# A change to a kernel

A Trainium2 kernel in raw Bass for eight cores. Each change is traced through the code before it is run; then its result is given, and at the end why.

## The inputs

From the reference program:

~~~python
kernel_name = 'mk_macaron_d1_jaxref_r4_82e7c3'
_drawn_inputs = setup_inputs
def setup_inputs(seed: int=0):
    np.random.seed(seed)
    _w = jnp.asarray
    def _L0_attn_setup():
        import jax, jax.numpy as jnp
        import numpy as np
        B, L, E, H = (1, 1024, 256, 16)
        D = E // H
        EPS = 1e-06
        key = jax.random.key(seed)
        k1, k2, k3 = jax.random.split(key, 3)
        x = jax.random.normal(k1, (B, L, E), dtype=jnp.float32)
        qkv_w = jax.random.normal(k2, (E, 3 * E), dtype=jnp.float32) / np.sqrt(E)
        qkv_b = jnp.zeros((3 * E,), dtype=jnp.float32)
        out_w = jax.random.normal(k3, (E, E), dtype=jnp.float32) / np.sqrt(E)
        out_b = jnp.zeros((E,), dtype=jnp.float32)
        return {'x': x, 'qkv_w': qkv_w, 'qkv_b': qkv_b, 'out_w': out_w, 'out_b': out_b}
    _L0_attn_in = _L0_attn_setup()
    def _L0_ffn_setup():
        import jax, jax.numpy as jnp
        import numpy as np
        DIM = 256
        HIDDEN = 768
        SCALE = 1.0 / 127.0
        def _dequant(w_int, dtype):
            return w_int.astype(dtype) * jnp.asarray(SCALE, dtype)
        key = jax.random.key(seed)
        k_x, k_g, k_u, k_d = jax.random.split(key, 4)
        x = jax.random.normal(k_x, (4, 512, DIM), dtype=jnp.float32)
        w_gate = jax.random.randint(k_g, (HIDDEN, DIM), -127, 128, dtype=jnp.int32)
        w_up = jax.random.randint(k_u, (HIDDEN, DIM), -127, 128, dtype=jnp.int32)
        w_down = jax.random.randint(k_d, (DIM, HIDDEN), -127, 128, dtype=jnp.int32)
        return {'x': x, 'w_gate': w_gate, 'w_up': w_up, 'w_down': w_down}
    _L0_ffn_in = _L0_ffn_setup()
    _d = {'L0_attn_x': _L0_attn_in['x'], 'L0_attn_qkv_w': _L0_attn_in['qkv_w'], 'L0_attn_qkv_b': _L0_attn_in['qkv_b'], 'L0_attn_out_w': _L0_attn_in['out_w'], 'L0_attn_out_b': _L0_attn_in['out_b'], 'L0_ffn_w_gate': _L0_ffn_in['w_gate'], 'L0_ffn_w_up': _L0_ffn_in['w_up'], 'L0_ffn_w_down': _L0_ffn_in['w_down']}
    _x0 = _d['L0_attn_x']
    _d['L0_attn_x'] = jax.random.normal(jax.random.fold_in(jax.random.key(seed), 1), (8, 1024, 256), dtype=_x0.dtype)
    del _x0
    return _d
def setup_inputs(seed=0):
    import zlib
    import numpy as np
    out = dict(_drawn_inputs(seed))
    spreads = {'L0_attn_qkv_b': (0.0, 2.0), 'L0_attn_out_b': (0.0, 2.0)}
    factors = {'L0_attn_qkv_w': 24.792, 'L0_attn_out_w': 8.0}
    for name, (base, spread) in spreads.items():
        noise = np.random.default_rng([zlib.crc32(name.encode()), seed]).standard_normal(out[name].shape)
        drawn = base * np.exp(spread * noise) if base else spread * noise
        out[name] = jnp.asarray(drawn.astype(out[name].dtype))
    for name, factor in factors.items():
        out[name] = (out[name] * factor).astype(out[name].dtype)
    return out
~~~

## The kernel

This version passes the check below. Parts that the changes do not touch are left out, as marked.

~~~python
from contextlib import ExitStack
import concourse.bass as bass
from concourse import mybir
FP32 = mybir.dt.float32
FP16 = mybir.dt.float16
I32 = mybir.dt.int32
ALU = mybir.AluOpType
ACT = mybir.ActivationFunctionType
AX = mybir.AxisListType
CORES = 8
P = 128
L, E, H = 1024, 256, 16
D = E // H
F = 768
HALF = L // 2
T = HALF // P
PAIR = 2 * P
SUB = P // 2
GROUP = 32
KE = E // P
KF = F // P
# ... lines 22 to 28 left out
LIMITS = ((128.0, 0.0), (128.0, 0.0), (128.0, 0.0), (16.0, 2.0 ** -6), (16.0, 2.0 ** -6), (4096.0, 0.0))
NL = len(LIMITS)
GATE, UP = 0, 1
# ... lines 32 to 43 stand in the diff
N_LN = 6
N_GU = 2 * NS
N_DN = 8
N_CH = 2 * T
N_SUB = 2 * N_CH
N_PROJ = 8
N_VP = 4
def build(nc, x, w_gate, w_up, w_down, w_qkv, b_cols, b_v, w_out, b_out, out):
    x_t = x.rearrange("(h t p) e -> h p t e", h=2, p=P)
    out_t = out.rearrange("(h t p) e -> h p t e", h=2, p=P)
    with ExitStack() as ctx:
        def sb(name, shape, dt=FP32):
            return ctx.enter_context(nc.sbuf_tensor(name, shape, dt))
        def sem(name):
            return ctx.enter_context(nc.semaphore(name))
        ps = ctx.enter_context(nc.psum_tensor("ps", [P, 8, 512], FP32))
# ... lines 60 to 66 left out
        bqk_up = sb("bqk_up", [P, 4])
        bv = sb("bv", [P, E])
        bo = sb("bo", [P, E])
        ident = sb("ident", [P, P])
# ... lines 71 to 82 left out
        ones = sb("ones", [P, HALF])
# ... lines 84 to 98 left out
        within = sb("within", [1, 2 * NL])
        use_split = sb("use_split", [1, 1], I32)
        spare_act = sb("spare_act", [P, 1])
# ... lines 102 to 108 stand in the diff
        mean2 = sb("mean2", [P, T])
        gap = sb("gap", [P, T])
# ... lines 111 to 115 left out
        silu = sb("silu", [P, 2, HALF])
        hT = sb("hT", [P, 2, KF, HALF])
        h32 = sb("h32", [P, 2, HALF])
# ... lines 119 to 131 stand in the diff
        no_state = sb("no_state", [P, GROUP])
        den = sb("den", [P, T, GROUP])
        den_tok = sb("den_tok", [P, T, GROUP])
        rden_tok = sb("rden_tok", [P, T, H])
# ... lines 136 to 141 stand in the diff
        oT16 = oT[:, :, :].bitcast(FP16).rearrange("p k (s n) -> p k s n", s=2)
        gate_up_loaded = [[sem(f"w_{name}_loaded_{i}") for i in range(2)] for name in ("gate", "up")]
# ... lines 144 to 150 left out
        consts_ready = sem("consts_ready")
# ... lines 152 to 168 left out
        xn_ready = sem("xn_ready")
# ... lines 170 to 174 left out
        silu_done = sem("silu_done")
        h_done = sem("h_done")
# ... lines 177 to 179 left out
        res_done = sem("res_done")
        xb_done = sem("xb_done")
        proj_done = sem("proj_done")
        relu_done = sem("relu_done")
        min_done = sem("min_done")
        elu_done = sem("elu_done")
        kq_done = sem("kq_done")
        vp_done = sem("vp_done")
        v_done = sem("v_done")
        kt_done = sem("kt_done")
        ktok_done = sem("ktok_done")
        qz_done = sem("qz_done")
        kcum_done = sem("kcum_done")
        z_done = sem("z_done")
        den_done = sem("den_done")
        den_copied = sem("den_copied")
        rden_ready = sem("rden_ready")
        s_done = sem("s_done")
        masked = sem("masked")
# ... lines 199 to 212 left out
        res2_done = sem("res2_done")
# ... lines 214 to 221 left out
        def v_pair(keys, t, f, g):
            return v_tok[keys, t, f * 8 + 2 * g:f * 8 + 2 * g + 2, 0:D]
        def v_padded(keys, t, h):
            flat = v_tok[keys, t].rearrange("p h d -> p (h d)")
            at = 2 * D * h - D * (h % 2)
            return flat[:, at:at + 2 * D]
# ... lines 228 to 263 left out
        def _(pool):
            nc.gpsimd.memset(zeros16[:, :], 0.0).then_inc(zeros_ready, 1)
            nc.gpsimd.memset(minus_half[:, :], -0.5)
# ... lines 267 to 289 stand in the diff
                        s = n % NS
                        pool.wait_ge(h_hi_done, b * N_GU + (n + 1))
                        nc.gpsimd.tensor_tensor(hT16[:, s // KF, s % KF, 1, :], h32[:, n % 2, :],
                                                hT16[:, s // KF, s % KF, 0, :], ALU.subtract).then_inc(h_lo_done, 1)
            def lo_of_o(split, b, n):
                if split:
                    tok = slice(n % T * P, n % T * P + P)
                    pool.wait_ge(o_hi_done, b * N_CH + (n + 1))
                    nc.gpsimd.tensor_tensor(oT16[:, :, 1, tok], o32[:, :, tok], oT16[:, :, 0, tok],
                                            ALU.subtract).then_inc(o_lo_done, 1)
            def program(split, b):
                ln = b * N_LN
                pow_rstd(ln + 1)
                lo_of_h(split, b, (0,))
# ... lines 304 to 326 stand in the diff
                lo_of_h(split, b, range(18, 2 * NS - 1))
            program(True, 0)
            again_unless_within(pool, program)
        @block.scalar
        def _(act):
            def float16_of(j, i):
# ... lines 333 to 335 left out
                nc.scalar.activation(w16[:, :, cols], w[:, :, cols].bitcast(I32), ACT.Copy).then_inc(ready, 1)
# ... lines 337 to 340 left out
            def copy_xt(split, h, at):
                for i in range(2):
                    tok = slice(i * PAIR, i * PAIR + PAIR)
                    dst = xT16[:, h, :, 0, tok] if split else xT[:, h, :, tok]
                    act.wait_ge(xt_done, 2 * (at - 1) + i + 1)
                    nc.scalar.activation(dst, ps[:, XT_BANK[(at - 1) % N_LN] + i, :].rearrange("p (k n) -> p k n", k=KE),
                                         ACT.Copy).then_inc(xt_copied, 1)
            def gate(split, b, steps):
                for n in steps:
                    s = n % NS
                    act.wait_ge(gate_done, b * N_GU + (n + 1))
                    act.wait_ge(h_done, b * N_GU + (n - 1 + 2))
                    nc.scalar.activation(silu[:, n % 2, :], ps[:, GATE, :], ACT.Silu,
                                         scale=W_SCALE / XN_UP).then_inc(silu_done, 1)
                    if split:
# ... lines 356 to 365 stand in the diff
                        nc.scalar.activation(elu_m[:, 0, :], src, ACT.Relu, bias=minus_bqk[:, j:j + 1],
                                             scale=-c_att).then_inc(relu_done, 1)
                    else:
                        act.wait_ge(min_done, b * 4 + (2 * h + j // 2 + 1))
                    nc.scalar.activation(elu_r[:, j % 2, :], src, ACT.Relu, bias=bqk[:, j:j + 1], scale=c_att)
                    if j % 2 == 0:
# ... lines 372 to 386 stand in the diff
                if h:
                    act.wait_ge(state_done, b * 2 + h)
                for a in range(2):
                    for v in range(2):
                        last = nc.scalar.activation(
# ... lines 392 to 394 left out
                last.then_inc(kv_done, 1)
            def copy_den(b, h):
                act.wait_ge(den_done, b * 2 + (h + 1))
                nc.scalar.activation(den[:, :, :], ps[:, DEN, 0:P].rearrange("p (c i) -> p c i", i=GROUP), ACT.Identity,
                                     bias=den_eps[:, 0:1]).then_inc(den_copied, 1)
            def repeat_rden(b, h):
                act.wait_ge(rtok_done, b * 2 + (h + 1))
                nc.scalar.activation(rden_rep[:, :, :],
                                     rden_tok[:, :, :].rearrange("p c h -> p (c h)").unsqueeze(2).broadcast_to([P, T * H, D]),
                                     ACT.Copy).then_inc(rrep_done, 1)
            def copy_rden(split, b, h):
# ... lines 406 to 412 stand in the diff
                    tok = slice(n % T * P, n % T * P + P)
                    act.wait_ge(o_done, b * N_CH + (n + 1))
                    nc.scalar.activation(oT16[:, :, 0, tok], o32[:, :, tok], ACT.Copy).then_inc(o_hi_done, 1)
            def load_table(func):
                nc.scalar.activation(spare_act[:, 0:1], zero[:, 0:1], func)
            def program(split, b):
# ... lines 419 to 422 left out
                gate(split, b, (0, 1, 2))
                if split:
                    hi_of_attention_weights()
                gate(split, b, (3,))
# ... lines 427 to 447 stand in the diff
                copy_den(b, 1)
                repeat_rden(b, 1)
# ... lines 450 to 468 left out
        def _(dve):
# ... lines 470 to 494 left out
            def ln_apply(src, at):
                dve.wait_ge(rstd_ready, at)
                if at > 1:
                    dve.wait_ge(xt_done, 2 * (at - 1))
                for t in range(T):
                    last = nc.vector.tensor_scalar(xn[:, t, :], src[:, t, :], mean[:, t:t + 1],
                                                   rstd[:, t:t + 1], ALU.subtract, ALU.mult)
                    if t % 2:
                        last.then_inc(xn_ready, 1)
# ... lines 504 to 520 left out
            def last_lo_of_h(split, b, n):
                if split:
                    s = n % NS
                    dve.wait_ge(h_hi_done, b * N_GU + (n + 1))
                    dve.wait_ge(h_lo_done, b * N_GU + (n + 2))
                    nc.vector.tensor_tensor(hT16[:, s // KF, s % KF, 1, :], h32[:, n % 2, :],
                                            hT16[:, s // KF, s % KF, 0, :], ALU.subtract).then_inc(h_lo_done, 1)
            def residual(split, b, ffn, h):
                for i in range(2):
                    src = (xr if ffn else xin)[:, h, 2 * i:2 * i + 2, :]
                    dve.wait_ge(dn_done, b * N_DN + (4 * ffn + 2 * h + i + 1))
                    nc.vector.scalar_tensor_tensor(out=xr[:, h, 2 * i:2 * i + 2, :],
                                                   in0=ps[:, DOWN + i, :].rearrange("p (t e) -> p t e", t=2),
                                                   scalar=0.5 * W_SCALE / (H_UP if split else 1.0), in1=src,
# ... lines 535 to 544 stand in the diff
                c_att = 1.0 / (XN_UP * (W_UP if split else 1.0))
# ... lines 546 to 552 stand in the diff
                last.then_inc(v_done, 1)
            def scan(b, h):
                for f in range(KE):
# ... lines 556 to 569 stand in the diff
                if h:
                    first = kv[:, :, :, :, 0:1].rearrange("p f v e m -> p (f v e) m")
# ... lines 572 to 574 left out
                nc.vector.tensor_tensor_scan(state[:, h].rearrange("p f x m -> p (f x m)"),
                                             resume[:, :, :].rearrange("p x m -> p (x m)"),
                                             kv[:, :, :, :, :].rearrange("p f v e m -> p (f v e m)"),
                                             0.0, ALU.mult, ALU.add).then_inc(state_done, 1)
# ... lines 579 to 584 left out
            def normalise(split, b, n):
                tok = slice(n % T * P, n % T * P + P)
                dve.wait_ge(rden_ready, b * 4 + (n // 2 + 1))
                dve.wait_ge(pv_done, b * N_CH + (n // T + 1) * T)
                nc.vector.tensor_tensor(
                    (o32 if split else oT)[:, :, tok].rearrange("p f (a q) -> p a f q", a=2),
                    ps[:, NUM:NUM + 2, n % T * P:n % T * P + P].rearrange("p a (f q) -> p a f q", f=KE),
                    rden[:, n % T].rearrange("p f (a q) -> p a f q", a=2), ALU.mult).then_inc(o_done, 1)
            def attention_residual(split, b, h):
                dve.wait_ge(xb_done, b * 2 + (h + 1))
                for i in range(2):
                    dve.wait_ge(op_done, b * N_VP + (2 * h + i + 1))
# ... lines 597 to 603 stand in the diff
                for q in range(4):
                    rows = slice(GROUP * q, GROUP * q + GROUP)
                    nc.vector.memset(quad[rows, :], float(GROUP * q))
                    nc.vector.memset(quad_sub[rows, :], float(GROUP * (q % 2)))
                dve.wait_ge(index_steps, 1)
                nc.vector.tensor_tensor_scan(iota[:, :], row_ones[:, :], row_ones[:, :], 0.0,
                                             ALU.mult, ALU.add).then_inc(index_steps, 1)
                dve.wait_ge(index_steps, 2)
                nc.vector.transpose(in_quad[:, :], iota[:, 0:GROUP]).then_inc(index_steps, 1)
# ... lines 613 to 631 left out
            def biases(split, b):
# ... lines 633 to 635 left out
                nc.vector.tensor_scalar(bqk_up[:, :], bqk[:, :], XN_UP * (W_UP if split else 1.0), None,
                                        ALU.mult).then_inc(bqk_up_ready, 1)
# ... lines 638 to 644 left out
            def compare_with_limits():
                dve.wait_ge(hits_counted, 1)
# ... lines 647 to 665 stand in the diff
            for i, (most, fewest) in enumerate(LIMITS):
                nc.vector.memset(upper[:, i:i + 1], most)
# ... lines 668 to 677 left out
            def program(split, b):
                ln = b * N_LN
                def step(*ns):
                    for n in ns:
                        gate_times_up(split, b, n)
# ... lines 683 to 709 left out
                residual(split, b, 0, 0)
                own(res_done, b * N_DN + 2 + 2)
                ln_stats(xr[:, 0], ln + 3)
                step(7)
# ... lines 714 to 757 stand in the diff
                own(res2_done, b * 4 + 4)
                ln_stats(xr[:, 1], ln + 6)
                step(16)
                ln_apply(xr[:, 1], ln + 6)
# ... lines 762 to 789 left out
        def _(pe):
            HI, LO = 0, 1
            pairs = ((HI, HI), (HI, LO), (LO, HI))
            def product(dst, terms):
                for i, (stationary, moving) in enumerate(terms):
                    last = nc.tensor.matmul(dst, stationary, moving, start=(i == 0), stop=(i == len(terms) - 1))
                return last
            def keep_clock(bank, count):
                for _ in range(count):
                    nc.tensor.matmul(ps[:, bank, :], zeros16[:, 0:P], zeros16[:, :], start=True, stop=True)
            def transpose_xn(at):
                for i in range(2):
                    pe.wait_ge(xn_ready, 2 * (at - 1) + i + 1)
                    for f in range(KE):
                        for t in (2 * i, 2 * i + 1):
                            col = f * PAIR + (t % 2) * P
                            last = nc.tensor.transpose(ps[:, XT_BANK[(at - 1) % N_LN] + i, col:col + P],
                                                       xn[:, t, f * P:f * P + P], ident[:, :])
                    last.then_inc(xt_done, 1)
            def wait_xt(split, at):
                pe.wait_ge(xt_copied, 2 * at)
                if split:
                    pe.wait_ge(xt_lo_done, 2 * at)
            def gate_up(split, b, n, parts=(0, 1)):
                h, m = divmod(n % NS, KF)
                cols = slice(m * P, m * P + P)
                for j in parts:
# ... lines 817 to 821 left out
                    else:
                        w = (wg, wu)[j]
                        terms = [(w[:, k, cols], xT[:, h, k, :]) for k in range(KE)]
# ... lines 825 to 831 left out
            def down(split, b, *steps):
                for n in steps:
# ... lines 834 to 838 left out
                    for i in range(2):
                        if k == 0:
                            pe.wait_ge(res_done, b * N_DN + (4 * ffn + 2 * h + i - 1 + 2))
                        for t in (2 * i, 2 * i + 1):
                            tok = slice(t * P, t * P + P)
                            dst = ps[:, DOWN + i, (t % 2) * E:(t % 2) * E + E]
                            parts = [hT16[:, h, k, r, tok] for r in (HI, LO)] if split else [hT[:, h, k, tok]]
                            for r, part in enumerate(parts):
                                last = nc.tensor.matmul(dst, part, (wd16 if split else wd)[:, k, :],
                                                        start=(k == 0 and r == 0 and t % 2 == 0), stop=(k == KF - 1),
# ... lines 849 to 869 stand in the diff
                        if split:
                            terms = [(xT16[:, h, k, s, tok], wqkv16[:, k, r, 2 * E:3 * E])
                                     for k in range(KE) for s, r in pairs]
                        else:
                            terms = [(xT[:, h, k, tok], wqkv[:, k, 2 * E:3 * E]) for k in range(KE)]
                        last = product(ps[:, V_BANK[h] + i, (t % 2) * E:(t % 2) * E + E], terms)
                    last.then_inc(vp_done, 1)
            def transpose_k(b, h):
                pe.wait_ge(kq_done, b * N_PROJ + (4 * h + 4 + 2))
                for i in range(2):
                    pe.wait_ge(v_done, b * N_VP + (2 * h + i + 1))
# ... lines 881 to 888 stand in the diff
                    pe.wait_ge(qz_done, b * 8 + (4 * (n // T) + 4))
                if i == 0 and n > 0:
                    pe.wait_ge(masked, b * N_CH + (0, 1, 2, 3, 4, 4, 5, 7)[n])
                if i == 1:
                    pe.wait_ge(s_done, b * 2 * N_CH + (2 * n + 1))
                for f in range(KE):
                    for g in (2 * i, 2 * i + 1):
                        rows = slice(GROUP * g, GROUP * g + GROUP)
# ... lines 897 to 904 stand in the diff
                pe.wait_ge(ktok_done, b * N_VP + (2 * h + 2))
                if h:
                    pe.wait_ge(o_done, b * N_CH + T)
                for c in range(T):
                    for f in range(KE):
                        for g in range(4):
                            rows = slice(GROUP * g, GROUP * g + GROUP)
                            col = f * P + GROUP * g
                            at = (c * KE + f) * GROUP
# ... lines 914 to 920 stand in the diff
                pe.wait_ge(state_done, b * 2 + (h + 1))
                for c in range(T):
                    for f in range(KE):
                        for a in range(2):
                            at = c * P + a * SUB
                            m = 2 * c + a
                            for g in range(4):
                                rows = slice(GROUP * g, GROUP * g + GROUP)
                                if m:
                                    before = state[rows, h, f, :, m - 1]
# ... lines 931 to 937 stand in the diff
                c = n % T
                if c == 0:
                    pe.wait_ge(past_done, b * 2 + (n // T + 1))
                pe.wait_ge(masked, b * N_CH + (n + 1))
                for f in range(KE):
                    col = c * P + f * SUB
                    for v in range(2):
                        for g in range(4):
# ... lines 946 to 978 stand in the diff
                        pe.wait_ge(o_lo_done if split else o_done, b * N_CH + (T * h + t + 1))
                        if split:
                            terms = [(oT16[:, f, s, tok], wo16[:, f, r, :]) for f in range(KE) for s, r in pairs]
                        else:
                            terms = [(oT[:, f, tok], wo[:, f, :]) for f in range(KE)]
                        last = product(ps[:, OUT_BANK[h] + i, (t % 2) * E:(t % 2) * E + E], terms)
                    last.then_inc(op_done, 1)
            def program(split, b):
# ... lines 987 to 1006 left out
                gate_up(split, b, 7)
                gate_up(split, b, 8)
                down(split, b, 6)
# ... lines 1010 to 1078 stand in the diff
                down(split, b, 13)
                output(split, b, 1)
                gate_up(split, b, 15)
# ... lines 1082 to 1133 left out
~~~

## The check

Each version is built for the chip and then run in the instruction-level simulator with its race detector on. The run must end, and the outputs must be finite and agree with the reference within bounds. A version can fail by a data race, a semaphore race, a deadlock, NaN or inf, wrong values, a read of memory that it has not written, or a refusal by the build. The simulator fills memory that was never written with NaN and refuses most reads of bytes that still belong to an earlier tile. The race detector takes semaphore waits and drains, with what follows from them, as order. Queue order serves between TensorE's matmuls and transposes, except in the row-tile case below; on another engine it does not order a compute instruction's write after an earlier compute instruction's read, whatever the distance. It also counts as data races, when nothing orders them, two engines on one PSUM bank and 32-partition quadrant, reads included; two matmuls from different row tiles of one tiling mode into one bank and quadrant; and two Pool instructions in which different Q7 cores both read or both write the same 16 partitions, the cores being counted from each operand's start partition. A wait on an engine's compute instruction covers its earlier compute instructions. Most reads of SBUF or PSUM bytes last written under another tensor's name are refused, padding included.

## Change 1, to the kernel above

~~~diff
--- before.py
+++ after.py
@@ -32,12 +32,12 @@
 DOWN = 2
 SC = 4
 NUM = 6
-XT_BANK = (SC, SC, SC, DOWN, DOWN, SC)
-PROJ_BANK = (GATE, UP, SC, SC + 1)
-SC_BANK = (SC, SC, SC, SC, SC, DOWN, SC, SC)
-DEN = GATE
-V_BANK = (NUM, DOWN)
-OUT_BANK = (DOWN, SC)
+XT_BANK = (SC, SC, SC, DOWN, GATE, SC)
+PROJ_BANK = ((GATE, UP, SC, SC + 1), (GATE, UP, DOWN, DOWN + 1))
+DEN = DOWN
+V_BANK = (NUM, GATE)
+KT_BANK = (NUM, DOWN)
+OUT_BANK = (GATE, SC)
 WARM = (26, 3, 4, 4, 5, 4)
 NS = 2 * KF
 PARTS = (slice(0, 2 * P), slice(2 * P, F))
@@ -102,7 +102,6 @@
         spare = sb("spare", [P, 10])
         xin = sb("xin", [P, 2, T, E])
         xr = sb("xr", [P, 2, T, E])
-        xb = sb("xb", [P, 2, T, E])
         xn = sb("xn", [P, T, E])
         xT = sb("xT", [P, 2, KE, HALF])
         stats = sb("stats", [P, T, 6])
@@ -119,13 +118,10 @@
         elu_m = sb("elu_m", [P, 2, HALF])
         elu_e = sb("elu_e", [P, 2, HALF])
         elu_r = sb("elu_r", [P, 2, HALF])
-        kT = sb("kT", [P, KE, HALF])
-        qT = sb("qT", [P, KE, HALF])
-        qz = sb("qz", [P, KE, 2, HALF])
+        qz = sb("qz", [P, 2, KE, 2, HALF])
         kcum = sb("kcum", [P, 2, KE, HALF])
-        z = sb("z", [P, KE, HALF])
         k_tok = sb("k_tok", [P, T, E])
-        v_tok = sb("v_tok", [P, T, H, 2 * D])
+        v_tok = sb("v_tok", [P, 2 * T, H, 2 * D])
         scores = sb("scores", [P, 3, 2, 2, KE, 2, SUB])
         kv = sb("kv", [P, KE, 2, D, 2 * T])
         state = sb("state", [P, 2, KE, GROUP, 2 * T])
@@ -136,6 +132,9 @@
         rden = sb("rden", [P, T, KE, P])
         oT = sb("oT", [P, KE, HALF])
         o32 = sb("o32", [P, KE, HALF])
+        kT = hT[:, :, 0:KE]
+        qT = hT[:, :, KE:2 * KE]
+        z = hT[:, :, 2 * KE:3 * KE]
         rden_rep = elu_m[:, :, :].rearrange("p j n -> p (j n)").rearrange("p (x d) -> p x d", d=D)
         xT16 = xT[:, :, :, :].bitcast(FP16).rearrange("p h k (s n) -> p h k s n", s=2)
         hT16 = hT[:, :, :, :].bitcast(FP16).rearrange("p h k (s n) -> p h k s n", s=2)
@@ -267,23 +266,25 @@
             nc.gpsimd.memset(den_eps[:, :], DEN_EPS)
             nc.gpsimd.memset(zero[:, :], 0.0).then_inc(consts_ready, 1)
             nc.gpsimd.memset(ones[:, :], 1.0)
-            nc.gpsimd.memset(v_tok[:, :, :, :], 0.0).then_inc(consts_ready, 1)
+            nc.gpsimd.memset(v_tok[:, 0:T], 0.0)
+            nc.gpsimd.memset(v_tok[:, T:2 * T], 0.0).then_inc(consts_ready, 1)
             pool.wait_ge(consts_ready, 1)
             def pow_rstd(at):
                 pool.wait_ge(var_ready, at)
                 nc.gpsimd.tensor_tensor(rstd[:, :], var_eps[:, :], minus_half[:, :], ALU.pow).then_inc(rstd_ready, 1)
             def add_b_out(b, h):
-                pool.wait_ge(res_done, b * N_DN + (2 * h + 2 + 2))
-                nc.gpsimd.tensor_tensor(xb[:, h], xr[:, h], bo[:, :].unsqueeze(1).broadcast_to([P, T, E]),
+                pool.wait_ge(xn_ready, 2 * (b * N_LN + h + 3))
+                nc.gpsimd.tensor_tensor(xr[:, h], xr[:, h], bo[:, :].unsqueeze(1).broadcast_to([P, T, E]),
                                         ALU.add).then_inc(xb_done, 1)
-            def attention_in(b, h):
+            def second_heads(b, h):
                 for f in range(KE):
                     pool.wait_ge(kq_done, b * N_PROJ + (4 * h + f + 1 + 2))
-                    nc.gpsimd.tensor_tensor(qz[:, f, 1, :], qT[:, f, :],
+                    nc.gpsimd.tensor_tensor(qz[:, h, f, 1, :], qT[:, h, f, :],
                                             parity[:, 1:2].broadcast_to([P, HALF]), ALU.mult).then_inc(qz_done, 1)
+            def head_sums(b, h):
                 for f in range(KE):
                     pool.wait_ge(kcum_done, b * 4 + (2 * h + f + 1))
-                    nc.gpsimd.tensor_tensor(z[:, f, :], qT[:, f, :], kcum[:, h, f, :], ALU.mult).then_inc(z_done, 1)
+                    nc.gpsimd.tensor_tensor(z[:, h, f, :], qT[:, h, f, :], kcum[:, h, f, :], ALU.mult).then_inc(z_done, 1)
             def lo_of_h(split, b, steps):
                 if split:
                     for n in steps:
@@ -304,23 +305,20 @@
                 pow_rstd(ln + 2)
                 lo_of_h(split, b, range(1, 7))
                 pow_rstd(ln + 3)
-                lo_of_h(split, b, (7, 8, 9, 10))
-                attention_in(b, 0)
+                lo_of_h(split, b, range(7, 12))
+                second_heads(b, 0)
+                head_sums(b, 0)
+                pow_rstd(ln + 4)
                 add_b_out(b, 0)
-                lo_of_h(split, b, (11,))
-                pow_rstd(ln + 4)
-                lo_of_o(split, b, 0)
-                lo_of_o(split, b, 1)
-                lo_of_o(split, b, 2)
-                lo_of_o(split, b, 3)
-                attention_in(b, 1)
+                for n in range(T):
+                    lo_of_o(split, b, n)
+                second_heads(b, 1)
                 pow_rstd(ln + 5)
+                head_sums(b, 1)
                 add_b_out(b, 1)
                 lo_of_h(split, b, (12, 13))
-                lo_of_o(split, b, 4)
-                lo_of_o(split, b, 5)
-                lo_of_o(split, b, 6)
-                lo_of_o(split, b, 7)
+                for n in range(T, 2 * T):
+                    lo_of_o(split, b, n)
                 lo_of_h(split, b, (14, 15))
                 pow_rstd(ln + 6)
                 lo_of_h(split, b, (16,))
@@ -356,10 +354,10 @@
                         act.wait_ge(h_done, b * N_GU + (n + 1 + 2))
                         nc.scalar.activation(hT16[:, s // KF, s % KF, 0, :], h32[:, n % 2, :],
                                              ACT.Copy).then_inc(h_hi_done, 1)
-            def elu_parts(split, b, h):
+            def elu_parts(split, b, h, js=range(4)):
                 c_att = 1.0 / (XN_UP * (W_UP if split else 1.0))
-                for j in range(4):
-                    src = ps[:, PROJ_BANK[j], :]
+                for j in js:
+                    src = ps[:, PROJ_BANK[h][j], :]
                     act.wait_ge(proj_done, b * N_PROJ + (4 * h + j + 1))
                     act.wait_ge(kq_done, b * N_PROJ + (4 * h + j - 1 + 2))
                     if j % 2 == 0:
@@ -372,15 +370,17 @@
                         act.wait_ge(relu_done, b * 4 + (2 * h + j // 2 + 1))
                     nc.scalar.activation(elu_e[:, j % 2, :], elu_m[:, j % 2, :], ACT.Exp,
                                          scale=c_att if j % 2 else -1.0).then_inc(elu_done, 1)
-                for f in range(KE):
+                for f in js:
+                    if f >= KE:
+                        continue
                     act.wait_ge(kq_done, b * N_PROJ + (4 * h + f + 1 + 2))
-                    nc.scalar.activation(qz[:, f, 0, :], qT[:, f, :], ACT.Copy,
+                    nc.scalar.activation(qz[:, h, f, 0, :], qT[:, h, f, :], ACT.Copy,
                                          scale=parity[:, 0:1]).then_inc(qz_done, 1)
             def copy_k(b, h):
                 for i in range(2):
                     act.wait_ge(kt_done, b * N_VP + (2 * h + i + 1))
                     nc.scalar.activation(k_tok[:, 2 * i:2 * i + 2, :],
-                                         ps[:, V_BANK[h] + i, :].rearrange("p (t e) -> p t e", t=2),
+                                         ps[:, KT_BANK[h] + i, :].rearrange("p (t e) -> p t e", t=2),
                                          ACT.Copy).then_inc(ktok_done, 1)
             def copy_kv(b, h):
                 act.wait_ge(ku_done, b * 2 + (h + 1))
@@ -406,7 +406,7 @@
                 for i in range(2):
                     act.wait_ge(spread_done, b * 4 + (2 * h + i + 1))
                     nc.scalar.activation(rden[:, 2 * i:2 * i + 2],
-                                         ps[:, GATE + i, :].rearrange("p (c f q) -> p c f q", c=2, f=KE),
+                                         ps[:, DEN + i, :].rearrange("p (c f q) -> p c f q", c=2, f=KE),
                                          ACT.Copy, scale=O_UP if split else 1.0).then_inc(rden_ready, 1)
             def hi_of_o(split, b, n):
                 if split:
@@ -427,21 +427,19 @@
                 copy_xt(split, 1, ln + 2)
                 gate(split, b, range(4, 9))
                 copy_xt(split, 0, ln + 3)
-                gate(split, b, (9, 10))
+                gate(split, b, (9, 10, 11))
                 load_table(ACT.Exp)
                 elu_parts(split, b, 0)
-                load_table(ACT.Silu)
-                gate(split, b, (11,))
                 copy_k(b, 0)
                 copy_kv(b, 0)
-                load_table(ACT.Exp)
                 copy_den(b, 0)
+                repeat_rden(b, 0)
                 copy_xt(split, 1, ln + 4)
-                repeat_rden(b, 0)
                 copy_rden(split, b, 0)
+                elu_parts(split, b, 1, (0, 1))
                 for n in range(T):
                     hi_of_o(split, b, n)
-                elu_parts(split, b, 1)
+                elu_parts(split, b, 1, (2, 3))
                 load_table(ACT.Silu)
                 copy_k(b, 1)
                 copy_kv(b, 1)
@@ -535,10 +533,10 @@
                                                    op0=ALU.mult, op1=ALU.add).then_inc(res_done, 1)
             def min_of(b, h, j):
                 dve.wait_ge(proj_done, b * N_PROJ + (4 * h + j + 1))
-                nc.vector.tensor_scalar(elu_m[:, 1, :], ps[:, PROJ_BANK[j], :], bqk_up[:, j:j + 1], 0.0,
+                nc.vector.tensor_scalar(elu_m[:, 1, :], ps[:, PROJ_BANK[h][j], :], bqk_up[:, j:j + 1], 0.0,
                                         ALU.add, ALU.min).then_inc(min_done, 1)
             def q_or_k(b, h, j):
-                dst = (qT, kT)[j // 2][:, j % 2, :]
+                dst = (qT, kT)[j // 2][:, h, j % 2, :]
                 dve.wait_ge(elu_done, b * N_PROJ + (4 * h + j + 1))
                 nc.vector.tensor_tensor(dst, elu_e[:, j % 2, :], elu_r[:, j % 2, :], ALU.add).then_inc(kq_done, 1)
             def v_bank(split, b, h, i):
@@ -546,7 +544,7 @@
                 dve.wait_ge(vp_done, b * N_VP + (2 * h + i + 1))
                 for t in (2 * i, 2 * i + 1):
                     last = nc.vector.scalar_tensor_tensor(
-                        out=v_tok[:, t, :, 0:D],
+                        out=v_tok[:, T * h + t, :, 0:D],
                         in0=ps[:, V_BANK[h] + i, (t % 2) * E:(t % 2) * E + E].rearrange("p (h d) -> p h d", d=D),
                         scalar=c_att, in1=bv[:, :].rearrange("p (h d) -> p h d", d=D),
                         op0=ALU.mult, op1=ALU.add)
@@ -556,14 +554,14 @@
                     dve.wait_ge(kq_done, b * N_PROJ + (4 * h + 2 + f + 1 + 2))
                     if h:
                         dve.wait_ge(kcum_done, b * 4 + (f + 1))
-                    nc.vector.tensor_tensor_scan(kcum[:, h, f, :], ones[:, :], kT[:, f, :],
+                    nc.vector.tensor_tensor_scan(kcum[:, h, f, :], ones[:, :], kT[:, h, f, :],
                                                  kcum[:, 0, f, HALF - 1:HALF] if h else 0.0,
                                                  ALU.mult, ALU.add).then_inc(kcum_done, 1)
             def mask(b, n):
                 dve.wait_ge(s_done, b * 2 * N_CH + (2 * n + 2))
                 nc.vector.tensor_tensor(
                     scores[:, n % 3].rearrange("p w g f v q -> p (w g f v) q"),
-                    ps[:, SC_BANK[n]:SC_BANK[n] + 2, :].rearrange("p w (x q) -> p (w x) q", q=SUB),
+                    ps[:, SC:SC + 2, :].rearrange("p w (x q) -> p (w x) q", q=SUB),
                     causal_sub[:, :].unsqueeze(1).broadcast_to([P, H, SUB]), ALU.mult).then_inc(masked, 1)
             def states(b, h):
                 dve.wait_ge(kv_done, b * 2 + (h + 1))
@@ -597,7 +595,7 @@
                     nc.vector.scalar_tensor_tensor(out=xr[:, h, 2 * i:2 * i + 2, :],
                                                    in0=ps[:, OUT_BANK[h] + i, :].rearrange("p (t e) -> p t e", t=2),
                                                    scalar=1.0 / (O_UP * W_UP) if split else 1.0,
-                                                   in1=xb[:, h, 2 * i:2 * i + 2, :],
+                                                   in1=xr[:, h, 2 * i:2 * i + 2, :],
                                                    op0=ALU.mult, op1=ALU.add).then_inc(res2_done, 1)
             def identity():
                 nc.vector.memset(row_ones[:, :], 1.0).then_inc(index_steps, 1)
@@ -647,19 +645,19 @@
                 nc.vector.tensor_tensor(within[:, :], ps[0:1, NUM, 0:2 * NL], needed[:, :], ALU.is_ge).then_inc(check_steps, 1)
                 dve.wait_ge(check_steps, 2)
                 nc.vector.tensor_reduce(use_split[:, :], within[:, :], AX.X, ALU.min).then_inc(branch_ready, 1)
-            def projections_out(split, b, h):
+            def queries_out(b, h):
                 q_or_k(b, h, 0)
-                dve.wait_ge(consts_ready, 2)
                 dve.wait_ge(bqk_up_ready, b + 1)
                 min_of(b, h, 1)
                 q_or_k(b, h, 1)
+            def keys_out(b, h):
                 min_of(b, h, 3)
                 q_or_k(b, h, 2)
                 q_or_k(b, h, 3)
-            def values_and_scan(split, b, h):
+            def values_out(split, b, h):
+                dve.wait_ge(consts_ready, 2)
                 v_bank(split, b, h, 0)
                 v_bank(split, b, h, 1)
-                scan(b, h)
             def own(sem_, count):
                 dve.wait_ge(sem_, count)
             nc.vector.memset(no_state[:, :], 0.0)
@@ -714,44 +712,43 @@
                 ln_apply(xr[:, 0], ln + 3)
                 step(8)
                 lo_of_xt(split, 0, ln + 3)
-                step(9, 10)
-                projections_out(split, b, 0)
-                values_and_scan(split, b, 0)
-                step(11)
+                step(9, 10, 11)
+                queries_out(b, 0)
+                keys_out(b, 0)
+                values_out(split, b, 0)
+                scan(b, 0)
+                residual(split, b, 0, 1)
+                own(res_done, b * N_DN + 4 + 2)
                 mask(b, 0)
-                residual(split, b, 0, 1)
+                ln_stats(xr[:, 1], ln + 4)
                 states(b, 0)
-                own(res_done, b * N_DN + 4 + 2)
-                ln_stats(xr[:, 1], ln + 4)
                 mask(b, 1)
                 ln_apply(xr[:, 1], ln + 4)
                 reciprocals(b, 0)
                 mask(b, 2)
                 lo_of_xt(split, 1, ln + 4)
                 mask(b, 3)
-                normalise(split, b, 0)
-                normalise(split, b, 1)
-                normalise(split, b, 2)
-                normalise(split, b, 3)
-                projections_out(split, b, 1)
+                queries_out(b, 1)
+                for n in range(T):
+                    normalise(split, b, n)
+                keys_out(b, 1)
+                values_out(split, b, 1)
+                scan(b, 1)
                 attention_residual(split, b, 0)
                 own(res2_done, b * 4 + 2)
+                mask(b, 4)
                 ln_stats(xr[:, 0], ln + 5)
-                values_and_scan(split, b, 1)
-                mask(b, 4)
-                ln_apply(xr[:, 0], ln + 5)
                 states(b, 1)
                 mask(b, 5)
+                ln_apply(xr[:, 0], ln + 5)
                 reciprocals(b, 1)
+                mask(b, 6)
                 lo_of_xt(split, 0, ln + 5)
-                mask(b, 6)
+                mask(b, 7)
                 step(12)
-                mask(b, 7)
                 step(13)
-                normalise(split, b, 4)
-                normalise(split, b, 5)
-                normalise(split, b, 6)
-                normalise(split, b, 7)
+                for n in range(T, 2 * T):
+                    normalise(split, b, n)
                 step(14)
                 attention_residual(split, b, 1)
                 step(15)
@@ -849,21 +846,24 @@
                                                         skip_group_check=True)
                         if k == KF - 1:
                             last.then_inc(dn_done, 1)
-            def project_qk(split, b, h):
-                last_step = KF + 4 if h == 0 else NS - 1
-                for j in range(4):
+            def project_qk(split, b, h, js=range(4)):
+                for j in js:
                     col = j * P
                     if split:
                         terms = [(wqkv16[:, k, s, col:col + P], xT16[:, h, k, r, :])
                                  for k in range(KE) for s, r in pairs]
                     else:
                         terms = [(wqkv[:, k, col:col + P], xT[:, h, k, :]) for k in range(KE)]
-                    if j == 0:
-                        pe.wait_ge(silu_done, b * N_GU + last_step + 1)
-                    if j == 1:
-                        pe.wait_ge(h_done, b * N_GU + last_step + 1 + 2)
-                    product(ps[:, PROJ_BANK[j], :], terms).then_inc(proj_done, 1)
+                    if h == 0 and j == 0:
+                        pe.wait_ge(silu_done, b * N_GU + NS)
+                    if h == 0 and j == 1:
+                        pe.wait_ge(h_done, b * N_GU + NS + 2)
+                    if h == 1 and j == 2:
+                        pe.wait_ge(rden_ready, b * 4 + 2)
+                    product(ps[:, PROJ_BANK[h][j], :], terms).then_inc(proj_done, 1)
             def project_v(split, b, h):
+                if h:
+                    pe.wait_ge(kq_done, b * N_PROJ + (4 * h + 2 + 2))
                 for i in range(2):
                     for t in (2 * i, 2 * i + 1):
                         tok = slice(t * P, t * P + P)
@@ -881,8 +881,8 @@
                     for t in (2 * i, 2 * i + 1):
                         for f in range(KE):
                             col = (t % 2) * E + f * P
-                            last = nc.tensor.transpose(ps[:, V_BANK[h] + i, col:col + P],
-                                                       kT[:, f, t * P:t * P + P], ident[:, :])
+                            last = nc.tensor.transpose(ps[:, KT_BANK[h] + i, col:col + P],
+                                                       kT[:, h, f, t * P:t * P + P], ident[:, :])
                     last.then_inc(kt_done, 1)
             def score(b, n, i):
                 if i == 0 and n % T == 0:
@@ -897,8 +897,8 @@
                         col = i * KE * P + f * P
                         for a in range(2):
                             at = n % T * P + a * SUB
-                            last = nc.tensor.matmul(ps[a * SUB:a * SUB + SUB, SC_BANK[n] + g % 2, col:col + P],
-                                                    kT[rows, f, at:at + SUB], qz[rows, f, :, at:at + SUB],
+                            last = nc.tensor.matmul(ps[a * SUB:a * SUB + SUB, SC + g % 2, col:col + P],
+                                                    kT[rows, n // T, f, at:at + SUB], qz[rows, n // T, f, :, at:at + SUB],
                                                     start=True, stop=True)
                 last.then_inc(s_done, 1)
             def key_values(b, h):
@@ -914,7 +914,7 @@
                             for a in range(2):
                                 keys = slice(a * SUB, a * SUB + SUB)
                                 last = nc.tensor.matmul(ps[rows, NUM + a, at:at + GROUP],
-                                                        k_tok[keys, c, col:col + GROUP], v_pair(keys, c, f, g),
+                                                        k_tok[keys, c, col:col + GROUP], v_pair(keys, T * h + c, f, g),
                                                         start=True, stop=True)
                 last.then_inc(ku_done, 1)
             def past(b, h):
@@ -931,7 +931,7 @@
                                 else:
                                     before = state[rows, 0, f, :, 2 * T - 1] if h else no_state[rows, :]
                                 last = nc.tensor.matmul(ps[rows, NUM + a, c * P + f * SUB:c * P + f * SUB + SUB],
-                                                        before, qT[rows, f, at:at + SUB],
+                                                        before, qT[rows, h, f, at:at + SUB],
                                                         start=(c == 0 and f == 0), stop=False, skip_group_check=True)
                 last.then_inc(past_done, 1)
             def values(b, n):
@@ -946,33 +946,35 @@
                             for a in range(2):
                                 keys = slice(a * SUB, a * SUB + SUB)
                                 last = nc.tensor.matmul(ps[GROUP * g:GROUP * g + GROUP, NUM + a, col:col + SUB],
-                                                        v_padded(keys, c, 8 * f + 2 * g + v),
+                                                        v_padded(keys, n, 8 * f + 2 * g + v),
                                                         scores[keys, n % 3, g % 2, g // 2, f, v, :],
                                                         start=False, stop=True, skip_group_check=True)
                 last.then_inc(pv_done, 1)
-            def denominators(b, h, n):
+            def denominators(b, h):
                 pe.wait_ge(z_done, b * 4 + (2 * h + 2))
-                pe.wait_ge(silu_done, b * N_GU + n + 1)
+                if h == 0:
+                    pe.wait_ge(res_done, b * N_DN + 4 + 2)
+                else:
+                    pe.wait_ge(ktok_done, b * N_VP + 4)
                 for f in range(KE):
                     for j in range(4):
                         rows = slice(GROUP * j, GROUP * j + GROUP)
                         last = nc.tensor.matmul(ps[rows, DEN, 0:P], head_sel[:, f, :],
-                                                z[:, f, :].rearrange("p (c j i) -> p j c i", j=4, i=GROUP)[:, j],
+                                                z[:, h, f, :].rearrange("p (c j i) -> p j c i", j=4, i=GROUP)[:, j],
                                                 start=(f == 0), stop=(f == KE - 1), skip_group_check=True)
                 last.then_inc(den_done, 1)
-            def spread(b, h, n):
+            def spread(b, h):
                 pe.wait_ge(rrep_done, b * 2 + (h + 1))
-                pe.wait_ge(h_done, b * N_GU + n + 1 + 2)
                 for c in range(T):
                     for f in range(KE):
                         last = nc.tensor.transpose(
-                            ps[:, GATE + c // 2, (c % 2) * E + f * P:(c % 2) * E + f * P + P],
+                            ps[:, DEN + c // 2, (c % 2) * E + f * P:(c % 2) * E + f * P + P],
                             rden_rep[:, c * H + 8 * f:c * H + 8 * f + 8, :].rearrange("p h d -> p (h d)"), ident[:, :])
                     if c % 2:
                         last.then_inc(spread_done, 1)
             def output(split, b, h):
                 if h == 0:
-                    pe.wait_ge(res_done, b * N_DN + 4 + 2)
+                    pe.wait_ge(v_done, b * N_VP + 4)
                 for i in range(2):
                     for t in (2 * i, 2 * i + 1):
                         tok = slice(t * P, t * P + P)
@@ -1010,69 +1012,61 @@
                 transpose_xn(ln + 3)
                 gate_up(split, b, 9)
                 gate_up(split, b, 10)
+                gate_up(split, b, 11)
                 wait_xt(split, ln + 3)
                 if split:
                     pe.wait_ge(split_ready, 2)
                 project_qk(split, b, 0)
                 project_v(split, b, 0)
-                down(split, b, 7)
-                pe.wait_ge(elu_done, b * N_PROJ + 2)
-                gate_up(split, b, 11)
+                down(split, b, 7, 8, 9, 10, 11)
+                score(b, 0, 0)
                 transpose_k(b, 0)
-                score(b, 0, 0)
-                down(split, b, 8)
                 score(b, 0, 1)
-                down(split, b, 9, 10)
                 key_values(b, 0)
-                down(split, b, 11)
                 score(b, 1, 0)
-                denominators(b, 0, 11)
+                denominators(b, 0)
                 score(b, 1, 1)
                 past(b, 0)
                 values(b, 0)
                 score(b, 2, 0)
                 values(b, 1)
                 score(b, 2, 1)
+                pe.wait_ge(den_copied, b * 2 + 1)
                 transpose_xn(ln + 4)
+                score(b, 3, 0)
                 values(b, 2)
-                score(b, 3, 0)
-                spread(b, 0, 11)
                 score(b, 3, 1)
+                wait_xt(split, ln + 4)
+                spread(b, 0)
+                project_qk(split, b, 1, (0, 1))
                 values(b, 3)
-                pe.wait_ge(rden_ready, b * 4 + 2)
-                wait_xt(split, ln + 4)
-                pe.wait_ge(masked, b * N_CH + T)
-                project_qk(split, b, 1)
+                project_qk(split, b, 1, (2, 3))
+                project_v(split, b, 1)
                 output(split, b, 0)
-                pe.wait_ge(res2_done, b * 4 + 2)
-                project_v(split, b, 1)
-                keep_clock(NUM, WARM[4])
+                score(b, 4, 0)
                 transpose_k(b, 1)
-                score(b, 4, 0)
-                keep_clock(UP, WARM[5])
                 score(b, 4, 1)
                 key_values(b, 1)
                 score(b, 5, 0)
-                denominators(b, 1, 11)
+                denominators(b, 1)
                 score(b, 5, 1)
+                transpose_xn(ln + 5)
                 past(b, 1)
-                pe.wait_ge(masked, b * N_CH + 6)
-                transpose_xn(ln + 5)
                 values(b, 4)
                 score(b, 6, 0)
+                spread(b, 1)
                 values(b, 5)
                 score(b, 6, 1)
-                spread(b, 1, 11)
-                values(b, 6)
-                score(b, 7, 0)
-                pe.wait_ge(rden_ready, b * 4 + 4)
                 wait_xt(split, ln + 5)
                 gate_up(split, b, 12, (0,))
+                score(b, 7, 0)
+                values(b, 6)
+                gate_up(split, b, 12, (1,))
                 score(b, 7, 1)
-                gate_up(split, b, 12, (1,))
                 gate_up(split, b, 13, (0,))
                 values(b, 7)
                 gate_up(split, b, 13, (1,))
+                pe.wait_ge(rden_ready, b * 4 + 4)
                 down(split, b, 12)
                 gate_up(split, b, 14, (0,))
                 gate_up(split, b, 14, (1,))
~~~

### Trace

1. Hunks in order.
- Bank constants: XT_BANK, PROJ_BANK (now per half), DEN=DOWN, V_BANK, new KT_BANK, OUT_BANK; SC_BANK is dropped.
- `xb` is removed. kT, qT and z lose their own tensors and become slices of `hT`; `qz` gains a half index; `v_tok` doubles.
- Pool: two memsets of `v_tok`; `add_b_out` in place in `xr`; `attention_in` split into `second_heads` and `head_sums`; program reordered.
- ACT: `elu_parts` takes `js`; `copy_k` uses KT_BANK; `copy_rden` reads DEN; order changed.
- DVE: indices per half; masks always on SC; queries, keys, values and scan split; reordered.
- PE: `project_qk` waits, the `project_v` wait, transposes, scores, `denominators`, `spread`, `output` and the program order.

2. Aliasing on `hT`, shape [P, 2, 6, 512]. kT is slots 0:2, qT 2:4, z 4:6. Does a write to kT[:,0] or qT[:,0] hit activations still needed by `down`? Steps 0 to 5 use half 0. `residual(split, b, 0, 0)` on DVE waits `dn_done` 2 before `queries_out(b, 0)`, and that covers them. Half 1 is first overwritten by `queries_out(b, 1)`, after `residual(split, b, 0, 1)` waited `dn_done` 4. Pool's z[:,0] follows `kcum_done`, hence the same DVE point. Both halves close.

3. Reuse by the second FFN. Step 12 has s=0, slot 0 of half 0, which is kT[:,0,0]. Its last PE reader is score 3. DVE runs `mask(b, 7)` before `step(12)`, and that waits `s_done` 16, later than score 3. ACT's high part waits on `h_done` from that step. z[:,0] in slots 4 and 5 was read by `denominators(b, 0)`, also earlier on PE. This closes.

4. `rden_rep` lies in `elu_m`. `repeat_rden(b, 0)` fills it and `spread(b, 0)` reads it. ACT's next write, `elu_parts(split, b, 1, (0, 1))`, follows `copy_rden`, which waited `spread_done` 2. DVE's `min_of(b, 1, 1)` waits `proj_done` 6, an increment of a PE instruction issued after `spread`. A wait on an engine's compute instruction covers its earlier compute instructions, so it is ordered.

5. `add_b_out` in place: Pool waits `xn_ready` 2*(h+3), 6 for h=0. These are both signalled halves of `ln_apply(xr[:, 0], ln + 3)`, so the statistics and the apply have finished reading. `attention_residual` waits `xb_done`. Ordered.

6. PSUM at the start of attention. `project_qk(split, b, 0)` j=0 waits `silu_done` 12 and j=1 waits `h_done` 14, so GATE and UP are free. SC and SC+1 held XT for ln+3, covered by `wait_xt`. `denominators(b, 0)` writes DOWN after `res_done` 6. The XT transposes at DOWN follow `den_copied` 1. `spread(b, 0)` follows `wait_xt`. These close.

7. PE order around the first score. The old program had `transpose_k(b, 0)` and then `score(b, 0, 0)`. `transpose_k` waits `kq_done` 4h+4+2 = 6. The new program is `project_v(split, b, 0)`, `down(split, b, 7, 8, 9, 10, 11)`, `score(b, 0, 0)`, `transpose_k(b, 0)`. The question is which wait now orders the read of kT. In `score` with n=0, i=0 the printed line is `pe.wait_ge(qz_done, b * 8 + (4 * (n // T) + 4))`, value 4. The `masked` wait needs n > 0 and the `s_done` wait needs i == 1.

8. What `qz_done` 4 implies. ACT gives two increments and Pool gives two. Pool's `second_heads(b, 0)` waits `kq_done` 3 (f=0) and 4 (f=1). With the base of 2 that means q_or_k j=0 and j=1, the two writes of qT. ACT goes through j=0..3; before j=3 it waits `kq_done` 3-1+2 = 4, again only j=1. Its qz copies wait for 3 and 4. kT[:,0,0] is written by `q_or_k(b, 0, 2)`, raising `kq_done` to 5, and kT[:,0,1] by `q_or_k(b, 0, 3)`, raising it to 6. Neither ACT nor Pool has waited for 5 or 6 by the time it gives its second `qz_done` increment.

9. Does another wait between `project_v` and the score cover it? `project_v` with h=0 skips `if h:`. The downs for steps 7 to 11 have k=1..5, so no `res_done` wait. Their operands are the FFN activations of steps up to 11, which DVE makes in `step(9, 10, 11)` before `queries_out`; Pool finishes `lo_of_h(range(7, 12))` before `second_heads`. Lines 834 to 838, inside `down`, are left out; nothing printed suggests a wait on keys there. The removed `pe.wait_ge(elu_done, b * N_PROJ + 2)` would not cover keys either.

10. Hand trip. ACT finishes Exp j=3 and `elu_done` is 4. DVE may then run `q_or_k(b, 0, 3)`. ACT copies qz f=0 and f=1 in parallel; Pool did its two earlier. `qz_done` reaches 4 with no relation to DVE's write. PE then takes `kT[rows, n // T, f, at:at + SUB]`, with n//T=0 and f=0,1, as stationary operand. Different engines write and read hT slots 0 and 1, and no semaphore edge joins them. Favourable timing would not create that edge.

11. The same swap in half 1. `score(b, 4, 0)` precedes `transpose_k(b, 1)`, but `output(split, b, 0)` before it waits `v_done` 4. DVE issues `values_out(split, b, 1)` after `keys_out(b, 1)`, so all keys are covered. Half 1 closes, and half 0 has no such wait.

12. Remaining places. `consts_ready` still reaches 2: the first `v_tok` memset is on the same engine before the signalled one. `v_bank` waits for it in `values_out`. `project_v` for h=1 waits `kq_done` 8 before overwriting GATE and UP, matching the q reads. ACT's `hi_of_o` between the two `elu_parts` calls needs `normalise`, which DVE issues before `keys_out(b, 1)`; no cycle shows.

13. Weighing: the unordered kT write against `score(b, 0, 0)` exists on every schedule of these waits and comes early in attention. No deadlock or illegal operand was found ahead of it. The forecast is a data race report on `hT` between DVE and TensorE.

Verdict before the run: it fails with a data race (chance of passing: 7 in 100).

### Result

The version failed with a data race.

~~~text
RaceCondition: Single-core race (core 0)
READ(hT) without proper synchronization with prior op WRITE(hT) which is DVE instruction #122, but this READ is only synchronized with DVE instructions through #121.
Prior Instruction I-921 : DVE TensorTensor wait:S[elu_done]>=3 out=[dt.float32@hT_set:[[6144, 128], [1, 512]]] in=[dt.float32@elu_e_set:[[1024, 128], [1, 512]], dt.float32@elu_r_set:[[1024, 128], [1, 512]]] op=AluOpType.add  update:S[kq_done]++1
Current Instruction I-1873 :  PE Matmult wait:S[qz_done]>=4 out=[dt.float32@ps_set+2048:[[4096, 64], [1, 128]]] in=[dt.float32@qz_set:[[4096, 32], [512, 2], [1, 64]], dt.float32@hT_set:[[6144, 32], [1, 64]]] start_tensor_calc=True stop_tensor_calc=True tile_size=(32, 64) tile_position=(0, 0) 
~~~

## Trying a fix

Steps 7 to 10 found it: I-1873 is the score's Matmult with qz_done>=4; I-921, DVE #122, writes hT. A kq_done wait in score keeps the order. Likewise n=5 waits masked 4, but without SC_BANK it overwrites SC, unread by mask 4; it needs 5.

~~~diff
--- before.py
+++ after.py
@@ -888,6 +888,7 @@
                 if i == 0 and n % T == 0:
                     pe.wait_ge(qz_done, b * 8 + (4 * (n // T) + 4))
+                    pe.wait_ge(kq_done, b * N_PROJ + (4 * (n // T) + 4 + 2))
                 if i == 0 and n > 0:
-                    pe.wait_ge(masked, b * N_CH + (0, 1, 2, 3, 4, 4, 5, 7)[n])
+                    pe.wait_ge(masked, b * N_CH + n)
                 if i == 1:
                     pe.wait_ge(s_done, b * 2 * N_CH + (2 * n + 1))
~~~

kq_done 6 follows both key writes of half 0, and DVE reaches it without any later TensorE work. masked 5 comes from mask(b, 4), whose scores and output(split, b, 0) precede score(b, 5, 0), so no cycle appears. The remaining risk is a third fault, hidden so far, in the reused banks, the slices of hT or a left-out line; the printed waits show none. Chance of passing: 84 in 100.

The patched version passed the check.

The run confirms that the check passes with both hunks; neither was tested alone, and the patched version was not run on a chip. The patch cures the fault and keeps the new call order. It gives up starting score 0 before both key writes of half 0. For n=4 the `kq_done` wait is redundant after `output(split, b, 0)`, and for n=6 `masked` 6 adds nothing to `transpose_xn(ln + 5)`. Putting `transpose_k(b, 0)` first again would also order the keys.

## Why change 1 failed

The deciding rule, from the Trainium skill's architecture overview, is that engines run in parallel and order only through semaphores. Before the change, `transpose_k(b, 0)` stood ahead of `score(b, 0, 0)` and lent it the wait on the keys.

A chip could therefore read the feed-forward activations that slots 0 and 1 of `hT` still hold in place of the keys. How often was not run.

For the score banks the rule is that a bank may be rewritten only after its last reader. DOWN as `SC_BANK[5]` kept score 5 off the banks that `mask(b, 4)` reads.

The trace in hindsight. The forecast was right. Steps 7 to 10 decided it and hold. Step 9 leaned on the omitted lines of `down`; the result settles that they hold no wait that covers the keys. The trace missed a second fault, which no run reported: `SC_BANK[5]` was DOWN and became SC, yet `score(b, 5, 0)` kept its old `masked` count, with no earlier printed PE wait covering `mask(b, 4)`. The patched version does not have it. For n=6 the value 5 was covered by `transpose_xn(ln + 5)`, whose `xn_ready` follows `mask(b, 5)` on DVE.

To carry over. When calls on one engine are swapped, list the waits the earlier call lent to the later one and check every operand of the later one, its output bank included, against its own waits and those that still stand ahead of it on its engine. When a rotating bank table collapses to one bank, recompute the wait counts that were tuned to it.
